# Decoder layer: self-attention, mLSTM cross-attention, and a top-two mixture of experts

A Trainium2 kernel in raw Bass, and a series of changes to it. Each change is traced through the code, then its result is given.

The kernel runs one decoder layer on 16 sequences of 128 tokens: softmax self-attention, an mLSTM cross-attention stage, a top-two router and tiled expert matmuls. Each engine has its own instruction stream, and counting semaphores order every hand-over between engines; most dependent steps on the vector engine go through `chain.link`. In the mLSTM stage six decay tiles are cycled: sync loads a tile, `decays`, `mask` and `weigh` work on it in place on the scalar, gpsimd and vector engines, and `weighted` multiplies it into `bank[n % 2]`, from which `keep_u` copies. A loop of quads from -1 to 3 overlaps the tiles of the next quad with normalising the current one into `xn_all` and with transposing and routing the quad before. Gpsimd applies gamma and beta to quads 0 to 2 and the vector engine to quad 3, each raising `xn_ready` once per quad.

## The inputs

The reference program's inputs, by name, type and shape:

~~~text
x: float32 [16, 128, 256]
ctx_1024: float32 [16, 128, 256]
L0_attn_Wq: float32 [256, 1024]
L0_attn_Wkv: float32 [256, 2048]
L0_attn_Wo: float32 [1024, 256]
L0_attn_bo: float32 [256]
L0_xattn_igate_kernel: float32 [768, 4]
L0_xattn_igate_bias: float32 [4]
L0_xattn_fgate_kernel: float32 [768, 4]
L0_xattn_fgate_bias: float32 [4]
L0_xattn_rms_scale: float32 [64]
L0_ffn_gamma: float32 [256]
L0_ffn_beta: float32 [256]
L0_ffn_Wr: float32 [256, 8]
L0_ffn_br: float32 [8]
L0_ffn_W1: float32 [8, 256, 1024]
L0_ffn_b1: float32 [8, 1024]
L0_ffn_W2: float32 [8, 1024, 256]
L0_ffn_b2: float32 [8, 256]
~~~

## The kernel

This version passes the check below. Parts that the changes do not touch are left out, as marked.

~~~python
from contextlib import ExitStack
import concourse.bass as bass
from concourse import mybir
F32 = mybir.dt.float32
F32R = mybir.dt.float32r
I32 = mybir.dt.int32
U32 = mybir.dt.uint32
ALU = mybir.AluOpType
ACT = mybir.ActivationFunctionType
AX = mybir.AxisListType
P = 128
LN_EPS = 1e-5
MLSTM_EPS = 1e-6
RMS_EPS = 1e-6
class Chain:
    def __init__(self, eng, sem):
        self.eng, self.sem, self.base, self.k = eng, sem, 0, 0
    def start(self, base):
        self.base, self.k = base, 0
    def link(self, ins):
        self.k += 1
        ins.then_inc(self.sem, 1)
        self.eng.wait_ge(self.sem, self.base + self.k)
def decoder_layer(nc, x, ctx, wq, wkv, wo, bo, ig_w, ig_b, fg_w, fg_b, rms, gamma, beta,
                  wr, br, w1, b1, w2, b2, out):
    B, S, D = x.shape
    INNER = wq.shape[1]
    HD = 64
    NH = INNER // HD
    KC = D // P
    PAIRS = B // 2
    HG = NH // 4
    STEPS = 2 * HG
    IC = INNER // P
    SCALE = float(HD) ** -0.5
    XH = ig_w.shape[1]
    E, _, F = w1.shape
    FC = F // P
    QUADS = B // 4
    N_TILES = (2 * B * S + E + E * (P - 1)) // P
    N_SLOTS = N_TILES * P
    MAX_E_TILES = B * S // P + 1
    assert S == P and D == 2 * P and NH == 16 and XH == 4 and XH * HD == D and N_TILES % 2 == 0
    es = ExitStack()
    with es:
        def sb(name, shape, dt=F32):
            return es.enter_context(nc.sbuf_tensor(name, shape, dt))
        def sem(name):
            return es.enter_context(nc.semaphore(name))
# ... lines 50 to 52 left out
        def over(area, base, name, words):
            return nc.alloc_sbuf_tensor_at(name, [P, words], F32R, offset=base + area)
        W_WORDS = KC * F + FC * D
# ... lines 56 to 84 left out
        def carve(area, n):
            v = area[:, off[0]:off[0] + n]
            off[0] += n
            return v
# ... lines 89 to 119 left out
        BH = B * XH
        gi, gf, logf, tln, cum, gdiff, gmax, ones_bh = [carve(work, S)[0:BH, :] for _ in range(8)]
        off[0] = 0
        BATCH_TILES = 6
# ... lines 124 to 131 left out
        ROUT = B * E
# ... lines 133 to 178 left out
        gates_dram = nc.dram_tensor("gates_dram", [2 * XH, B * S], F32, kind="Internal").ap()
        gmax_dram = nc.dram_tensor("gmax_dram", [BH, S], F32, kind="Internal").ap()
        xg_dram = nc.dram_tensor("xg_dram", [N_SLOTS, D], F32, kind="Internal").ap()
        y_dram = nc.dram_tensor("y_dram", [N_SLOTS, D], F32, kind="Internal").ap()
# ... lines 183 to 188 left out
        bank = [es.enter_context(nc.psum_tensor(f"bank{i}", [P, 512], F32)) for i in range(8)]
# ... lines 190 to 310 left out
        def fillers(s, more):
            own = {0: ([("q", 2)], [("k", 2)]), 1: ([("q", 3)], [("v", 1, 0)]), 2: ([("k", 3)], [("v", 0, 1)]),
                   3: ([("v", 1, 1)], []), 4: ([("o", 0, 0)], []), 6: ([], [("o", 1, 0), ("w", 0, 0)]),
                   7: ([("o", 0, 1)], [("w", 0, 1)])}.get(s, ([], []))
            nxt = {3: ([], [("x", 0), ("x", 1)]), 4: ([], [("q", 0)]), 5: ([("k", 0)], [("q", 1)]),
                   6: ([("k", 1)], []), 7: ([("v", 0, 0)], [])}.get(s, ([], [])) if more else ([], [])
            return own[0] + nxt[0], own[1] + nxt[1]
        TAIL = [("w", 1, 0), ("o", 1, 1), ("w", 1, 1)]
        def step(s):
            return s // 4, s // 2 % 2, s % 2
        def schedule(more):
            units = [u for s in range(STEPS) for part in fillers(s, more) for u in part] + TAIL
            return [u for u in units if u[0] != "w"]
        def los(units):
            return sum(u[0] in "xo" for u in units)
        FIRST = [("x", 0), ("x", 1), ("q", 0), ("q", 1), ("k", 0), ("k", 1), ("v", 0, 0)]
        N_FIRST, N_USES, N_LOS = len(FIRST), len(schedule(True)), los(schedule(True))
        assert N_USES % 2 == 0
        def ring(n):
            return ps_proj[(N_FIRST + n) % 2]
        block = es.enter_context(nc.Block())
        @block.sync
        def _(sp):
# ... lines 334 to 338 left out
            sp.dma_start(wo_raw, wo.rearrange("(c p) n -> p c n", p=P)).then_inc(wo_loaded, 16)
            sp.dma_start(bo_rep[:, :], bo[None, :].broadcast_to([P, D])).then_inc(bo_loaded, 16)
            sp.dma_start(xres[:, :, :], x.rearrange("b s d -> s b d")).then_inc(x_loaded, 16)
            for w, b, r in ((ig_w, ig_b, 0), (fg_w, fg_b, XH)):
                sp.dma_start(gw[:, :, r:r + XH], w.rearrange("(c p) n -> p c n", p=P)).then_inc(small_loaded, 16)
                sp.dma_start(gb[r:r + XH, :], b[:, None]).then_inc(small_loaded, 16)
            sp.dma_start(wr_sb[:, :, :], wr.rearrange("(c p) n -> p c n", p=P)).then_inc(small_loaded, 16)
            sp.dma_start(br_rep[:, :], br[None, :].broadcast_to([P, E])).then_inc(small_loaded, 16)
            sp.dma_start(rms_rep[:, :], rms[None, :].broadcast_to([P, HD])).then_inc(small_loaded, 16)
            sp.dma_start(gamma_rep, gamma[None, :].broadcast_to([P, D])).then_inc(gamma_loaded, 16)
            sp.dma_start(beta_rep, beta[None, :].broadcast_to([P, D])).then_inc(gamma_loaded, 16)
            sp.wait_ge(proj_done, 2)
            sp.dma_start(xs[:, :, :], x[2:4].rearrange("b s d -> s b d")).then_inc(xs_loaded, 16)
            X_POS = schedule(True).index(("x", 1)) + 1
# ... lines 353 to 357 left out
            ROW = N_SLOTS * D // P
# ... lines 359 to 365 left out
            def stage(p, par):
                sp.dma_start(x1s[par], xres[:, bass.ds(2 * p, 2), :]).then_inc(staged[par], 16)
                sp.dma_start(cs_[par], ctx[bass.ds(2 * p, 2)].rearrange("b s d -> s b d")).then_inc(staged[par], 16)
            def store_gates(p):
                sp.wait_ge(gates_ready, p + 1)
                sp.dma_start(gates_dram[:, bass.ds(2 * S * p, 2 * S)], gates).then_inc(gates_stored, 16)
# ... lines 372 to 389 left out
            for b in range(B):
                if b >= BATCH_TILES:
                    sp.wait_ge(u_done, b - BATCH_TILES + 1)
                sp.dma_start(tiles[b % BATCH_TILES], gm_v[b][None, :, :].broadcast_to([P, XH, S]))\
                    .then_inc(mrep_loaded[b % BATCH_TILES], 16)
            sp.wait_ge(xn_ready, QUADS)
            sp.dma_start(b1_rep, b1[None, :, :].broadcast_to([P, E, F])).then_inc(b1_loaded, 16)
            sp.wait_ge(scattered, 16 * 2 * B)
            for par in range(2):
# ... lines 399 to 402 left out
            def slots(j, par, more):
                if more:
                    sp.wait_ge(xgT_done, j + 3)
                    sp.dma_start(xg[par], xg_dram[bass.ds((j + 4) * P, P), :]).then_inc(xg_loaded[par], 16)
                sp.wait_ge(y_copied, j + 1)
                sp.dma_start(y_dram[bass.ds(j * P, P), :], ysb[par]).then_inc(y_stored[par], 16)
# ... lines 409 to 413 left out
            for q in range(QUADS):
                sp.wait_ge(out_ready, q + 1)
                sp.dma_start(out[4 * q:4 * q + 4].rearrange("b s d -> s b d"), xres[:, 4 * q:4 * q + 4, :])\
                    .then_inc(stored, 16)
            sp.wait_ge(stored, 16 * QUADS)
        @block.gpsimd
        def _(pool):
# ... lines 421 to 433 left out
            def load_weights(e, part):
                if part == 0:
                    pool.dma_start(w_raw[:, 0:KC * F].rearrange("p (c f) -> p c f", c=KC),
                                   w1[bass.ds(e, 1)].rearrange("e (c p) f -> p (e c) f", p=P))\
                        .then_inc(w_loaded[0], 16)
                else:
                    pool.dma_start(w_raw[:, KC * F:].rearrange("p (c n) -> p c n", c=FC),
                                   w2[bass.ds(e, 1)].rearrange("e (c p) n -> p (e c) n", p=P))\
                        .then_inc(w_loaded[1], 16)
# ... lines 443 to 463 left out
            for part in range(2):
                load_weights(0, part)
            for e in range(2):
                split_weights(e, e, True)
            def mask(n):
                pool.wait_ge(decay_done, n + 1)
                decay = tiles[n % BATCH_TILES]
                pool.affine_select(out=decay, in_=decay, compare_op=ALU.is_ge, fill=0.0, base=0,
                                   pattern=[[0, XH], [1, S]], channel_multiplier=-1).then_inc(masked, 1)
            def rstd_of(n):
                pool.wait_ge(var4_ready, n + 1)
                pool.tensor_tensor(rstd4[:, :], ve4[:, :], neghalf[:, 0:4], ALU.pow).then_inc(rstd4_ready, 1)
            pool.wait_ge(gamma_loaded, 32)
            for n in range(4):
                mask(n)
            for q in range(-1, QUADS):
                n = 4 * (q + 1)
                if q >= 0:
                    pool.wait_ge(sumsq_ready, q + 1)
                    pool.tensor_tensor(rsq[:, :], ssq[:, :], neghalf[:, :], ALU.pow).then_inc(rsq_ready, 1)
                    rstd_of(2 * q)
                    rstd_of(2 * q + 1)
                for b in range(n + 4, min(n + 8, B)):
                    mask(b)
                if 0 <= q < QUADS - 1:
                    xn4 = xn_all[:, 4 * q:4 * q + 4, :]
                    pool.wait_ge(xn_normed, q + 1)
                    pool.tensor_tensor(xn4, xn4, gamma_rep.unsqueeze(1).broadcast_to([P, 4, D]), ALU.mult)\
                        .then_inc(xn_scaled, 1)
                    pool.wait_ge(xn_scaled, q + 1)
                    pool.tensor_tensor(xn4, xn4, beta_rep.unsqueeze(1).broadcast_to([P, 4, D]), ALU.add)\
                        .then_inc(xn_ready, 1)
            pool.wait_ge(logits_read, QUADS)
            pool.iota(em8[:, :], [[1, E]], base=-E, channel_multiplier=0,
                      allow_small_or_imprecise_dtypes=True).then_inc(consts_ready, 1)
            pool.iota(io128[:, :], [[P, MAX_E_TILES]], base=0, channel_multiplier=0,
                      allow_small_or_imprecise_dtypes=True).then_inc(consts_ready, 1)
            pool.iota(iotile[:, :], [[1, N_TILES]], base=0, channel_multiplier=0,
                      allow_small_or_imprecise_dtypes=True).then_inc(consts_ready, 1)
            pool.memset(tri, 1.0).then_inc(tri_ready, 1)
            pool.memset(ones, 1.0).then_inc(tri_ready, 1)
            pool.wait_ge(tri_ready, 2)
            pool.affine_select(out=tri, in_=tri, compare_op=ALU.is_gt, fill=0.0, base=0, pattern=[[1, P]],
                               channel_multiplier=-1).then_inc(tri_ready, 1)
            pool.wait_ge(route_ready, 1)
            for b in range(B):
                for k in range(2):
                    pool.indirect_dma_start(xg_dram, bass.IndirectOffsetOnAxis(ap=slot[:, k, b:b + 1], axis=0),
                                            xn_all[:, b, :], None).then_inc(scattered, 16)
            def next_weights(e, z, more):
                pool.wait_ge(y_done, pool.value_load(tile_end[0:1, bass.ds(e - 2, 1)], min_val=1, max_val=N_TILES))
                split_weights(e, z, more)
# ... lines 516 to 524 left out
            for b in range(B):
                for k in range(2):
                    pool.indirect_dma_start(y_all[:, k, b, :], None, y_dram,
                                            bass.IndirectOffsetOnAxis(ap=slot[:, k, b:b + 1], axis=0))\
                        .then_inc(gathered[b // 4], 16)
            for q in range(QUADS):
                pool.wait_ge(var4_ready, 2 * QUADS + q + 1)
                pool.tensor_tensor(rstd4[:, :], ve4[:, :], neghalf[:, 0:4], ALU.pow).then_inc(rstd4_ready, 1)
        @block.tensor
        def _(pe):
            def three(out, l_hi, l_lo, r_hi, r_lo, start, stop):
                pe.matmul(out, l_hi, r_hi, start=start, stop=False)
                pe.matmul(out, l_hi, r_lo, start=False, stop=False)
                return pe.matmul(out, l_lo, r_hi, start=False, stop=stop)
            def unit(dst, kind, *a):
# ... lines 540 to 542 left out
                elif kind in "qk":
                    g, = a
                    hi, lo = (wq_hi, wq_lo) if kind == "q" else (wkv_hi, wkv_lo)
                    for j in range(2):
                        n = slice((2 * g + j) * P, (2 * g + j + 1) * P)
# ... lines 548 to 550 left out
                elif kind == "v":
                    b, half = a
                    t, n = slice(b * S, (b + 1) * S), slice(INNER + half * 512, INNER + (half + 1) * 512)
                    for c in range(KC):
                        last = three(dst[:, :], xT_hi[:, c, t], xT_lo[:, c, t], wkv_hi[:, c, n], wkv_lo[:, c, n],
                                     c == 0, c == KC - 1)
                else:
                    b, half = a
                    for c in range(4):
# ... lines 560 to 562 left out
            def scores(s):
                half, b, odd = step(s)
                r = HD * odd
                for h in range(4):
                    ch = 4 * half + h
                    last = pe.matmul(ps_score[s % 2][:, h * S:(h + 1) * S],
                                     qT[r:r + HD, ch, b * S:(b + 1) * S],
                                     kT[r:r + HD, ch, b * S:(b + 1) * S], start=True, stop=True)
                last.then_inc(scores_done, 1)
# ... lines 572 to 602 left out
                def copied(u):
                    pe.wait_ge(proj_copied, base + units.index(u) + 1)
# ... lines 605 to 647 left out
            def transposes(p, par):
                pe.wait_ge(staged[par], 16 * (p - par) + 32)
                for src, bk, done in zip((x1s[par], cs_[par]), pair_banks[par], (xT_done, ctxT_done)):
                    for c in range(KC):
                        for b in range(2):
                            last = pe.transpose(bk[:, (2 * c + b) * P:(2 * c + b + 1) * P],
                                                src[:, b, c * P:(c + 1) * P], ident[:, :])
                    last.then_inc(done, 1)
# ... lines 656 to 685 left out
            pe.wait_ge(aug_ready, 2)
            def weighted(n):
                pe.wait_ge(ct_done, n + 1)
                if n >= 2:
                    pe.wait_ge(u_copied, n - 1)
                for h in range(XH):
                    last = pe.matmul(bank[n % 2][:, h * (HD + 1):(h + 1) * (HD + 1)], tiles[n % BATCH_TILES][:, h, :],
                                     ctx_aug[:, n, h, :], start=True, stop=True)
                last.then_inc(u_done, 1)
            def xn_transposes(q):
                pe.wait_ge(xn_ready, q + 1)
                for c in range(KC):
                    for b in range(4):
                        last = pe.transpose(bank[2 + c][:, b * S:(b + 1) * S], xn_all[:, 4 * q + b, c * P:(c + 1) * P],
                                            ident[:, :])
                last.then_inc(xnT_done, 1)
            def logits(q):
                pe.wait_ge(xnT_copied, q + 1)
                for b in range(4):
                    for c in range(KC):
                        last = pe.matmul(bank[4][:, b * E:(b + 1) * E], xnT[:, c, b * S:(b + 1) * S], wr_sb[:, c, :],
                                         start=c == 0, stop=c == KC - 1)
                last.then_inc(logits_done, 1)
            for q in range(-1, QUADS):
                n = 4 * (q + 1)
                for b in range(n, min(n + 4, B)):
                    weighted(b)
                if q >= 1:
                    xn_transposes(q - 1)
                    logits(q - 1)
            xn_transposes(QUADS - 1)
            logits(QUADS - 1)
            pe.wait_ge(counts_in, 1)
            pe.wait_ge(tri_ready, 3)
            chosen = rt[7].rearrange("p b e -> p (b e)")
            pe.matmul(bank[0][:, 0:ROUT], tri, chosen, start=True, stop=True)
            pe.matmul(bank[1][:, 0:ROUT], ones, chosen, start=True, stop=True).then_inc(counts_out, 1)
            def slot_transposes(j, par):
                pe.wait_ge(xg_loaded[par], 8 * (j - par) + 16)
                for c in range(KC):
                    last = pe.transpose(bank[0][:, c * P:(c + 1) * P], xg[par][:, c * P:(c + 1) * P], ident[:, :])
                last.then_inc(xgT_done, 1)
            def hidden(j, par, half, e):
                if half == 0:
                    pe.wait_ge(xgT_split, j + 1)
                    pe.wait_ge(w_split, 2 * e + 1)
                if not isinstance(j, int) or j > 0:
                    pe.wait_ge(hid_biased, 2 * j + half - 1)
                z = e % 2
                for c in range(KC):
                    f = c * F + half * 512
                    hi, lo = w_pair[:, z, f:f + 512], w_pair[:, z, KC * F + f:KC * F + f + 512]
                    pe.matmul(bank[1 + half][:, :], xgT_hi[:, par, c, :], hi, start=c == 0, stop=False)
                    pe.matmul(bank[1 + half][:, :], xgT_hi[:, par, c, :], lo, start=False, stop=False)
                    last = pe.matmul(bank[1 + half][:, :], xgT_lo[:, par, c, :], hi, start=False, stop=c == KC - 1)
                last.then_inc(hid_done, 1)
            def hidden_transposes(j, par):
                for half in range(2):
                    pe.wait_ge(hid_biased, 2 * j + half + 1)
                    for c in range(4):
                        f = (4 * half + c) * P
                        last = pe.transpose(bank[3 + half][:, c * P:(c + 1) * P], hid[par][:, f:f + P], ident[:, :])
                    last.then_inc(hidT_done, 1)
            def expert_out(j, par, e):
# ... lines 750 to 752 left out
                for half in range(2):
                    pe.wait_ge(hidT_split, 2 * j + half + 1)
                    for c in range(4 * half, 4 * half + 4):
                        f = 2 * KC * F + 2 * c * D
                        both = (hidT_hi[:, par, c, :], w_pair[:, z, f:f + 2 * D], y[:, 0:2 * D])
                        one = (hidT_lo[:, par, c, :], w_pair[:, z, f:f + D], y[:, 0:D])
                        for l, r, o in ((both, one) if c < FC - 1 else (one, both)):
                            last = pe.matmul(o, l, r, start=c == 0 and l is both[0], stop=c == FC - 1 and l is both[0])
                last.then_inc(y_done, 1)
            def expert_of(j):
                return pe.value_load(tile_e[0:1, bass.ds(j, 1)], min_val=0, max_val=E - 1)
            def tile(j, par, ahead, e, e_next):
                if ahead >= 1:
                    hidden(j + 1, 1 - par, 0, e_next)
                hidden_transposes(j, par)
                if ahead >= 1:
                    hidden(j + 1, 1 - par, 1, e_next)
                if ahead >= 2:
                    pe.wait_ge(xgT_split, j + 2)
                    slot_transposes(j + 2, par)
                expert_out(j, par, e)
# ... lines 774 to 800 left out
        def _(act):
# ... lines 802 to 815 left out
            def exponentials(n, s):
                act.wait_ge(shifted, n + 1)
                nc.scalar.activation(probs[:, s % 2, :], probs[:, s % 2, :], ACT.Exp, scale=SCALE).then_inc(exp_done, 1)
# ... lines 819 to 857 left out
            act.wait_ge(tok_ready, 1)
            def decays(n):
                act.wait_ge(mrep_loaded[n % BATCH_TILES], 16 * (n // BATCH_TILES) + 16)
                tile = tiles[n % BATCH_TILES]
                for h in range(XH):
                    last = nc.scalar.activation(tile[:, h, :], tile[:, h, :], ACT.Exp,
                                                bias=g_tok[:, h * B + n:h * B + n + 1], scale=-1.0)
                last.then_inc(decay_done, 1)
            def router_copies(q):
                act.wait_ge(xnT_done, q + 1)
                for c in range(KC):
                    last = nc.scalar.copy(xnT[:, c, :], bank[2 + c][:, :])
                last.then_inc(xnT_copied, 1)
                act.wait_ge(logits_done, q + 1)
                nc.scalar.copy(lg_all[:, 4 * q:4 * q + 4, :], bank[4][:, 0:4 * E].rearrange("p (b e) -> p b e", b=4))\
                    .then_inc(logits_read, 1)
            def keep_u(n):
                act.wait_ge(u_done, n + 1)
                nc.scalar.copy(u_all[:, n, :], bank[n % 2][:, 0:XH * (HD + 1)]).then_inc(u_copied, 1)
            def squares(q):
                act.wait_ge(u_copied, 4 * q + 4)
                if q >= 1:
                    act.wait_ge(sumsq_ready, q)
                u4 = u_all[:, 4 * q:4 * q + 4, :].rearrange("p b (h e) -> p b h e", h=XH)
                nc.scalar.activation(sq.rearrange("p (b h e) -> p b h e", b=4, h=XH), u4[:, :, :, 0:HD], ACT.Square)\
                    .then_inc(sq_done, 1)
            for n in range(BATCH_TILES):
                decays(n)
            for q in range(-1, QUADS):
                n = 4 * (q + 1)
                if n < B:
                    for b in range(n, n + 4):
                        keep_u(b)
                    squares(q + 1)
                if q >= 1:
                    router_copies(q - 1)
                for b in range(n + BATCH_TILES, min(n + BATCH_TILES + 4, B)):
                    decays(b)
            router_copies(QUADS - 1)
            act.wait_ge(route_exp_in, 1)
            nc.scalar.activation(rt[1], rt[0], ACT.Exp).then_inc(route_exp_out, 1)
            def round_xg(j, par):
                act.wait_ge(xgT_done, j + 1)
                nc.scalar.copy(xgT_hi[:, par, :, :], bank[0][:, 0:KC * P].rearrange("p (c t) -> p c t", c=KC))\
                    .then_inc(xgT_rounded, 1)
            def relu(j, par):
                for half in range(2):
                    act.wait_ge(hidT_done, 2 * j + half + 1)
                    nc.scalar.activation(hidT_hi[:, par, 4 * half:4 * half + 4, :],
                                         bank[3 + half][:, :].rearrange("p (c t) -> p c t", c=4), ACT.Relu)\
                        .then_inc(hidT_rounded, 1)
            act.wait_ge(scattered, 16 * 2 * B)
            round_xg(0, 0)
            round_xg(1, 1)
            with act.Fori(0, N_TILES // 2 - 1) as t:
                for par in range(2):
                    relu(2 * t + par, par)
                    round_xg(2 * t + par + 2, par)
            relu(N_TILES - 2, 0)
            relu(N_TILES - 1, 1)
            for par in range(2):
                act.wait_ge(y_stored[par], 16 * (N_TILES // 2 + 1))
            act.dma_start(b2_sb, b2).then_inc(b2_loaded, 16)
            for g in range(QUADS):
                act.wait_ge(wgtT_done, g + 1)
                nc.scalar.copy(wgtT[:, 4 * g * S:4 * (g + 1) * S], bank[g % 2][0:E, :]).then_inc(wgtT_copied, 1)
        @block.vector
        def _(dve):
            chain = Chain(dve, dve_step)
            def soften(n, s):
                dve.wait_ge(scores_done, n + 1)
                sc = ps_score[s % 2][:, :].rearrange("p (h t) -> p h t", h=4)
                chain.link(nc.vector.tensor_reduce(mx[:, s % 2, :], sc, AX.X, ALU.max))
                m = mx[:, s % 2, :].unsqueeze(2).broadcast_to([P, 4, S])
                nc.vector.tensor_tensor(probs[:, s % 2, :].rearrange("p (h t) -> p h t", h=4), sc, m,
                                        ALU.subtract).then_inc(shifted, 1)
            def norm(n, s):
                half, b, odd = step(s)
                dve.wait_ge(pv_done, n + 1)
                pv = ps_pv[s % 2][:, 0:4 * (HD + 1)].rearrange("p (h e) -> p h e", h=4)
                chain.link(nc.vector.reciprocal(rsum[:, s % 2, :], pv[:, :, HD]))
                r = rsum[:, s % 2, :].unsqueeze(2).broadcast_to([P, 4, HD])
                o = o_sb[:, b, half * 512:(half + 1) * 512].rearrange("p (h z e) -> p h z e", h=4, z=2)[:, :, odd, :]
                nc.vector.tensor_tensor(o, pv[:, :, 0:HD], r, ALU.mult).then_inc(o_normed, 1)
            def rest(n, src, kind, *a):
                dve.wait_ge(proj_copied, n + 1)
                if kind == "x":
                    hi, lo = (t[:, :, a[0] * S:(a[0] + 1) * S] for t in (xT_hi, xT_lo))
                    i_ = src[:, 0:KC * P].rearrange("p (c t) -> p c t", c=KC)
                else:
                    hi, lo = (t[:, a[0], 4 * a[1]:4 * a[1] + 4, :] for t in (oT_hi, oT_lo))
                    i_ = src[:, :].rearrange("p (c t) -> p c t", c=4)
                dve.tensor_tensor(lo, i_, hi.bitcast(F32), ALU.subtract).then_inc(lo_done, 1)
            def read_wo(i, b):
                dve.wait_ge(wo_done, 2 * i + b + 1)
                nc.vector.tensor_tensor(yln[:, b, :], ps_wo[:, 0:D], bo_rep[:, :], ALU.add).then_inc(wo_read, 1)
            def moments(i, b):
                dve.wait_ge(wo_read, 2 * i + b + 2)
                chain.link(nc.vector.tensor_tensor(yln[:, b, :], yln[:, b, :], xres[:, 2 * i + b, :], ALU.add))
                chain.link(nc.vector.bn_stats(stats[:, b, :], yln[:, b, :]))
                dve.sem_inc(stats_seen, 1)
                chain.link(nc.vector.bn_aggr(mv[:, b, :], stats[:, b, :]))
            def normalise(i):
                nc.vector.tensor_scalar(ve[:, :], mv[:, :, 1], LN_EPS, None, ALU.add).then_inc(var_ready, 1)
                dve.wait_ge(rstd_ready, i + 1)
                for b in range(2):
                    last = nc.vector.tensor_scalar(xres[:, 2 * i + b, :], yln[:, b, :], mv[:, b, 0:1],
                                                   rstd[:, b:b + 1], ALU.subtract, ALU.mult)
                last.then_inc(x1_ready, 1)
            PER = 2 * STEPS + 6
# ... lines 968 to 1016 left out
            dve.wait_ge(gates_loaded, 32)
            chain.link(dve.tensor_scalar(logf, gf, -1.0, None, ALU.mult))
            dve.tensor_tensor(logf, logf, gf, ALU.min).then_inc(absf_done, 1)
            chain.link(dve.tensor_scalar(gf, gf, 0.0, None, ALU.min))
            dve.wait_ge(lnf_done, 1)
            chain.link(dve.tensor_tensor(logf, gf, tln, ALU.subtract))
            dve.wait_ge(aug_ready, 2)
            chain.link(dve.tensor_tensor_scan(cum, ones_bh, logf, 0.0, ALU.mult, ALU.add))
            chain.link(dve.tensor_tensor(gdiff, gi, cum, ALU.subtract))
            dve.tensor_tensor_scan(gmax, ones_bh, gdiff, -3.0e38, ALU.mult, ALU.max).then_inc(gmax_ready, 1)
            dve.wait_ge(gmax_ready, 1)
            dve.tensor_tensor(logf, cum, gmax, ALU.add).then_inc(m_ready, 1)
# ... lines 1029 to 1032 left out
            chain.link(dve.tensor_scalar(rms_rep[:, :], rms_rep[:, :], 1.0, None, ALU.add))
            rms1 = rms_rep[:, :].unsqueeze(1).broadcast_to([P, 16, HD])
            def weigh(n):
                dve.wait_ge(masked, n + 1)
                tile = tiles[n % BATCH_TILES]
                dve.scalar_tensor_tensor(tile, st_all[:, n, :, :], float(HD) ** -0.5, tile, ALU.mult, ALU.mult)\
                    .then_inc(ct_done, 1)
            def variance4(of):
                for b in range(4):
                    last = dve.bn_stats(stats4[:, b, :], of(b))
                chain.link(last)
                for b in range(4):
                    last = dve.bn_aggr(mv4[:, b, :], stats4[:, b, :])
                chain.link(last)
                dve.tensor_scalar(ve4[:, :], mv4[:, :, 1], LN_EPS, None, ALU.add).then_inc(var4_ready, 1)
            def normed4(n, of, to):
                dve.wait_ge(rstd4_ready, n + 1)
                for b in range(4):
                    last = dve.tensor_scalar(to(b), of(b), mv4[:, b, 0:1], rstd4[:, b:b + 1], ALU.subtract, ALU.mult)
                return last
            h4 = hq.rearrange("p (n e) -> p n e", e=HD)
            hb = hq.rearrange("p (b d) -> p b d", b=4)
            for q in range(-1, QUADS):
                n = 4 * (q + 1)
                four = slice(4 * q, 4 * q + 4)
                if q >= 0:
                    dve.wait_ge(u_copied, 4 * q + 4)
                    u4 = u_all[:, four, :].rearrange("p b (h e) -> p b h e", h=XH)
                    em4 = em_tok[:, :].rearrange("p (h b) -> p b h", b=B)[:, four, :]
                    d4 = den[:, :].rearrange("p (b h) -> p b h", b=4)
                    chain.link(dve.tensor_tensor(d4, u4[:, :, :, HD], em4, ALU.max))
                    chain.link(dve.tensor_scalar(den[:, :], den[:, :], MLSTM_EPS, None, ALU.add))
                    chain.link(dve.reciprocal(rden[:, :], den[:, :]))
                    dve.wait_ge(sq_done, q + 1)
                    chain.link(dve.tensor_reduce(ssq[:, :], sq.rearrange("p (n e) -> p n e", e=HD), AX.X, ALU.add))
                    chain.link(dve.scalar_tensor_tensor(ssq[:, :], ssq[:, :], 1.0 / HD, rden[:, :], ALU.mult, ALU.mult))
                    chain.link(dve.tensor_tensor(ssq[:, :], ssq[:, :], rden[:, :], ALU.mult))
                    dve.tensor_scalar(ssq[:, :], ssq[:, :], RMS_EPS, None, ALU.add).then_inc(sumsq_ready, 1)
                if n < B:
                    weigh(n)
                    weigh(n + 1)
                    weigh(n + 2)
                if q >= 0:
                    dve.wait_ge(rsq_ready, q + 1)
                    chain.link(dve.tensor_tensor(rden[:, :], rden[:, :], rsq[:, :], ALU.mult))
                    r4 = rden[:, :].rearrange("p (b h) -> p b h", b=4).unsqueeze(3).broadcast_to([P, 4, XH, HD])
                    chain.link(dve.tensor_tensor(hq.rearrange("p (b h e) -> p b h e", b=4, h=XH), u4[:, :, :, 0:HD],
                                                 r4, ALU.mult))
                    chain.link(dve.tensor_tensor(h4, h4, rms1, ALU.mult))
                    chain.link(dve.tensor_tensor(hb, hb, xres[:, four, :], ALU.add))
                    variance4(lambda b: hb[:, b, :])
                if n < B:
                    weigh(n + 3)
                if q >= 0:
                    chain.link(normed4(2 * q, lambda b: hb[:, b, :], lambda b: xres[:, 4 * q + b, :]))
                    variance4(lambda b: xres[:, 4 * q + b, :])
                    last = normed4(2 * q + 1, lambda b: xres[:, 4 * q + b, :], lambda b: xn_all[:, 4 * q + b, :])
                    if n < B:
                        last.then_inc(xn_normed, 1)
                    else:
                        chain.link(last)
                        xn4 = xn_all[:, four, :]
                        chain.link(dve.tensor_tensor(xn4, xn4, gamma_rep.unsqueeze(1).broadcast_to([P, 4, D]), ALU.mult))
                        dve.tensor_tensor(xn4, xn4, beta_rep.unsqueeze(1).broadcast_to([P, 4, D]), ALU.add)\
                            .then_inc(xn_ready, 1)
            def over_e(v):
                return v.unsqueeze(2).broadcast_to([P, B, E])
            def over_b(v):
                return v.unsqueeze(1).broadcast_to([P, B, E])
            dve.wait_ge(logits_read, QUADS)
            top, idx, tot, inv = (rsmall[:, k, :] for k in range(4))
            chain.link(dve.tensor_tensor(lg_all[:, :, :], lg_all[:, :, :], over_b(br_rep[:, :]), ALU.add))
            chain.link(dve.tensor_reduce(top, lg_all[:, :, :], AX.X, ALU.max))
            dve.tensor_tensor(rt[0], lg_all[:, :, :], over_e(top), ALU.subtract).then_inc(route_exp_in, 1)
            dve.wait_ge(route_exp_out, 1)
            chain.link(dve.tensor_reduce(tot, rt[1], AX.X, ALU.add))
            chain.link(dve.reciprocal(inv, tot))
            chain.link(dve.tensor_tensor(rt[1], rt[1], over_e(inv), ALU.mult))
            dve.wait_ge(consts_ready, 3)
            for k in range(2):
                sc_k, hot = score[:, k, :], rt[2 + k]
                chain.link(dve.tensor_reduce(sc_k, rt[1], AX.X, ALU.max))
                chain.link(dve.tensor_tensor(rt[4], rt[1], over_e(sc_k), ALU.is_equal))
                chain.link(dve.tensor_tensor(rt[4], rt[4], over_b(em8[:, :]), ALU.mult))
                chain.link(dve.tensor_reduce(idx, rt[4], AX.X, ALU.min))
                chain.link(dve.tensor_tensor(hot, over_b(em8[:, :]), over_e(idx), ALU.is_equal))
                if k == 0:
                    chain.link(dve.scalar_tensor_tensor(rt[1], hot, -2.0, rt[1], ALU.mult, ALU.add))
            dve.tensor_tensor(rt[7], rt[2], rt[3], ALU.add).then_inc(counts_in, 1)
            chain.link(dve.tensor_tensor(wgt[:, :, :], rt[2], over_e(score[:, 0, :]), ALU.mult))
            chain.link(dve.tensor_tensor(rt[4], rt[3], over_e(score[:, 1, :]), ALU.mult))
            chain.link(dve.tensor_tensor(wgt[:, :, :], wgt[:, :, :], rt[4], ALU.add))
            dve.wait_ge(counts_out, 1)
# ... lines 1126 to 1138 left out
            w_cnt = wide[:, 0:E * MAX_E_TILES].rearrange("p (e j) -> p e j", e=E)
            chain.link(dve.tensor_tensor(w_cnt, n1.unsqueeze(2).broadcast_to([P, E, MAX_E_TILES]),
                                         io128[:, :].unsqueeze(1).broadcast_to([P, E, MAX_E_TILES]), ALU.is_gt))
            chain.link(dve.tensor_reduce(tiles_e, w_cnt, AX.X, ALU.add))
            chain.link(dve.tensor_copy(ends, tiles_e))
# ... lines 1144 to 1150 left out
            w_tile = wide.rearrange("p (j e) -> p j e", e=E)
            chain.link(dve.tensor_tensor(w_tile, cur_e.unsqueeze(1).broadcast_to([P, N_TILES, E]),
                                         iotile[:, :].unsqueeze(2).broadcast_to([P, N_TILES, E]), ALU.is_le))
            chain.link(dve.tensor_reduce(tile_f[:, :], w_tile, AX.X, ALU.add))
            chain.link(dve.tensor_scalar(tile_e[:, :], tile_f[:, :], float(E - 1), None, ALU.min))
            chain.link(dve.tensor_copy(tile_end[:, :], cur_e))
            first = n1
            chain.link(dve.tensor_tensor(first, cur_e, tiles_e, ALU.subtract))
            chain.link(dve.tensor_scalar(first, first, float(P), None, ALU.mult))
            chain.link(dve.tensor_tensor(ends[0:E, :] if cur_e is ends2 else ends2[0:E, :], first[0:E, :],
                                         ident[0:E, 0:E], ALU.mult))
            chain.link(dve.tensor_reduce(zslot_f[:, :], (ends if cur_e is ends2 else ends2)[0:E, :], AX.X, ALU.add))
            chain.link(dve.tensor_copy(zslot[:, :], zslot_f[:, :]))
            chain.link(dve.tensor_tensor(before, before, over_b(first), ALU.add))
# ... lines 1165 to 1170 left out
            def bias(j, par, e, half):
                dve.wait_ge(hid_done, 2 * j + half + 1)
                dve.tensor_tensor(hid[par][:, half * 512:(half + 1) * 512], bank[1 + half][:, :],
                                  b1_rep[:, e, half * 512:(half + 1) * 512], ALU.add).then_inc(hid_biased, 1)
            def rows_out(j, par):
                dve.wait_ge(y_done, j + 1)
                dve.wait_ge(y_stored[par], 8 * (j - par) + 16)
                dve.tensor_reduce(ysb[par], bank[5 + par][:, :].rearrange("p (k n) -> p n k", k=2), AX.X, ALU.add)\
                    .then_inc(y_copied, 1)
            def expert_of(j):
                return dve.value_load(tile_e[0:1, bass.ds(j, 1)], min_val=0, max_val=E - 1)
# ... lines 1182 to 1186 left out
            def rest_xg(j, par):
                dve.wait_ge(xgT_rounded, j + 1)
                dve.tensor_tensor(xgT_lo[:, par, :, :], bank[0][:, 0:KC * P].rearrange("p (c t) -> p c t", c=KC),
                                  xgT_hi[:, par, :, :].bitcast(F32), ALU.subtract).then_inc(xgT_split, 1)
            def rest_hidden(j, par):
                for half in range(2):
                    dve.wait_ge(hidT_rounded, 2 * j + half + 1)
                    hi = hidT_hi[:, par, 4 * half:4 * half + 4, :].rearrange("p c t -> p (c t)")
                    lo = hidT_lo[:, par, 4 * half:4 * half + 4, :].rearrange("p c t -> p (c t)")
                    dve.scalar_tensor_tensor(lo, bank[3 + half][:, :], 0.0, hi.bitcast(F32), ALU.max, ALU.subtract)\
                        .then_inc(hidT_split, 1)
            def tile(j, par, ahead):
                if ahead >= 1:
                    e = expert_of(j + 1)
                    bias(j + 1, 1 - par, e, 0)
                rest_hidden(j, par)
                if ahead >= 1:
                    bias(j + 1, 1 - par, e, 1)
                if ahead >= 2:
                    rest_xg(j + 2, par)
                rows_out(j, par)
# ... lines 1208 to 1223 left out
            for q in range(QUADS):
# ... lines 1225 to 1227 left out
                for b in range(4 * q, 4 * q + 4):
                    dve.wait_ge(part_done, b + 1)
                    dve.scalar_tensor_tensor(zout[:, b % 4, :], y_all[:, 0, b, :], score[:, 0, b:b + 1],
                                             bank[3 + b % 4][:, 0:D], ALU.mult, ALU.add).then_inc(part_read, 1)
                    dve.wait_ge(part_read, b + 1)
                    chain.link(dve.scalar_tensor_tensor(zout[:, b % 4, :], y_all[:, 1, b, :], score[:, 1, b:b + 1],
# ... lines 1234 to 1237 left out
                variance4(lambda b: zout[:, b, :])
                normed4(2 * QUADS + q, lambda b: zout[:, b, :], lambda b: xres[:, 4 * q + b, :]).then_inc(out_ready, 1)
_INS = ['x', 'ctx_1024', 'L0_attn_Wq', 'L0_attn_Wkv', 'L0_attn_Wo', 'L0_attn_bo', 'L0_xattn_igate_kernel',
        'L0_xattn_igate_bias', 'L0_xattn_fgate_kernel', 'L0_xattn_fgate_bias', 'L0_xattn_rms_scale',
        'L0_ffn_gamma', 'L0_ffn_beta', 'L0_ffn_Wr', 'L0_ffn_br', 'L0_ffn_W1', 'L0_ffn_b1', 'L0_ffn_W2', 'L0_ffn_b2']
_OUTS = [((16, 128, 256), 'float32')]
def kernel(**inputs):
# ... lines 1245 to 1250 left out
    for name in _INS:
        a = _np.ascontiguousarray(inputs[name])
        arrays[f"in_{name}_dram"] = a
        args.append(nc.dram_tensor(f"in_{name}_dram", a.shape, _mybir.dt.from_np(a.dtype), kind="ExternalInput").ap())
    for i, (shape, dtype) in enumerate(_OUTS):
        dt = _mybir.dt.from_np(_np.dtype(dtype))
        args.append(nc.dram_tensor(f"out_{i}_dram", shape, dt, kind="ExternalOutput").ap())
# ... lines 1258 to 1262 left out
~~~

## The check

Each version is built for the chip and then run in the instruction-level simulator with its race detector on. The run must end, and the outputs must be finite and agree with the reference within bounds. A version can fail by a data race (a PSUM bank conflict among them), a semaphore race, a deadlock, NaN or inf, wrong values, a read of memory that it has not written, or a refusal by the build. The simulator fills memory that was never written with NaN and refuses most reads of bytes that still belong to an earlier tile.

## Change 1, to the kernel above

This one passes the check and is taken as given; some later changes start from it.

~~~diff
--- before.py
+++ after.py
@@ -485,7 +485,7 @@
                     rstd_of(2 * q + 1)
                 for b in range(n + 4, min(n + 8, B)):
                     mask(b)
-                if 0 <= q < QUADS - 1:
+                if q >= 0:
                     xn4 = xn_all[:, 4 * q:4 * q + 4, :]
                     pool.wait_ge(xn_normed, q + 1)
                     pool.tensor_tensor(xn4, xn4, gamma_rep.unsqueeze(1).broadcast_to([P, 4, D]), ALU.mult)\
@@ -885,13 +885,17 @@
                 decays(n)
             for q in range(-1, QUADS):
                 n = 4 * (q + 1)
-                if n < B:
-                    for b in range(n, n + 4):
-                        keep_u(b)
-                    squares(q + 1)
+                for b in range(n, min(n + 2, B)):
+                    keep_u(b)
                 if q >= 1:
                     router_copies(q - 1)
-                for b in range(n + BATCH_TILES, min(n + BATCH_TILES + 4, B)):
+                for b in range(n + BATCH_TILES, min(n + BATCH_TILES + 2, B)):
+                    decays(b)
+                if n < B:
+                    keep_u(n + 2)
+                    keep_u(n + 3)
+                    squares(q + 1)
+                for b in range(n + BATCH_TILES + 2, min(n + BATCH_TILES + 4, B)):
                     decays(b)
             router_copies(QUADS - 1)
             act.wait_ge(route_exp_in, 1)
@@ -1070,8 +1074,6 @@
                     dve.tensor_scalar(ssq[:, :], ssq[:, :], RMS_EPS, None, ALU.add).then_inc(sumsq_ready, 1)
                 if n < B:
                     weigh(n)
-                    weigh(n + 1)
-                    weigh(n + 2)
                 if q >= 0:
                     dve.wait_ge(rsq_ready, q + 1)
                     chain.link(dve.tensor_tensor(rden[:, :], rden[:, :], rsq[:, :], ALU.mult))
@@ -1082,19 +1084,17 @@
                     chain.link(dve.tensor_tensor(hb, hb, xres[:, four, :], ALU.add))
                     variance4(lambda b: hb[:, b, :])
                 if n < B:
-                    weigh(n + 3)
+                    weigh(n + 1)
                 if q >= 0:
                     chain.link(normed4(2 * q, lambda b: hb[:, b, :], lambda b: xres[:, 4 * q + b, :]))
                     variance4(lambda b: xres[:, 4 * q + b, :])
-                    last = normed4(2 * q + 1, lambda b: xres[:, 4 * q + b, :], lambda b: xn_all[:, 4 * q + b, :])
-                    if n < B:
-                        last.then_inc(xn_normed, 1)
-                    else:
-                        chain.link(last)
-                        xn4 = xn_all[:, four, :]
-                        chain.link(dve.tensor_tensor(xn4, xn4, gamma_rep.unsqueeze(1).broadcast_to([P, 4, D]), ALU.mult))
-                        dve.tensor_tensor(xn4, xn4, beta_rep.unsqueeze(1).broadcast_to([P, 4, D]), ALU.add)\
-                            .then_inc(xn_ready, 1)
+                if n < B:
+                    weigh(n + 2)
+                if q >= 0:
+                    normed4(2 * q + 1, lambda b: xres[:, 4 * q + b, :], lambda b: xn_all[:, 4 * q + b, :])\
+                        .then_inc(xn_normed, 1)
+                if n < B:
+                    weigh(n + 3)
             def over_e(v):
                 return v.unsqueeze(2).broadcast_to([P, B, E])
             def over_b(v):
~~~

## Change 2, to the kernel above

~~~diff
--- before.py
+++ after.py
@@ -485,7 +485,7 @@
                     rstd_of(2 * q + 1)
                 for b in range(n + 4, min(n + 8, B)):
                     mask(b)
-                if 0 <= q < QUADS - 1:
+                if q >= 0:
                     xn4 = xn_all[:, 4 * q:4 * q + 4, :]
                     pool.wait_ge(xn_normed, q + 1)
                     pool.tensor_tensor(xn4, xn4, gamma_rep.unsqueeze(1).broadcast_to([P, 4, D]), ALU.mult)\
~~~

The change makes gpsimd run the gamma and beta steps on `xn_all` for every quad from 0, including the last. Two things are to be checked: whether each quad of `xn_all` is scaled and shifted exactly once before `xn_transposes` reads it, and whether `xn_normed` is incremented once for every value that gpsimd waits for.

For quads 0, 1 and 2 the vector engine only normalises into `xn_all`, and gpsimd multiplies by `gamma_rep` and adds `beta_rep`. At `q` = 3 `n` is 16, so the vector engine takes its `else` branch and applies both itself, raising `xn_ready` to 4. Gpsimd's guard now admits the same quad. Quad 3 thus has two owners, a fault in itself, but gpsimd's multiply stands behind `pool.wait_ge(xn_normed, q + 1)`.

That wait asks for 4. The vector loop runs `last.then_inc(xn_normed, 1)` under `if n < B:`, which holds for `n` = 4, 8 and 12: three increments. Gpsimd stops there, so the second scaling is never issued.

The tensor engine still passes `xn_transposes(3)` and `logits(3)`, and `logits_read` reaches 4. The vector engine then needs `consts_ready` 3, which comes from three `pool.iota` calls behind gpsimd's blocked wait. `counts_in` stays 0 and holds the tensor engine; `scattered` never reaches 512, which holds sync and scalar. All five engines stand still.

Verdict: it deadlocks.

Result: the version deadlocked.

~~~text
DeadlockException: Deadlock detected!
simulate(): machine quiescent with 25 timeline(s) still parked — deadlock:
  core 0 I-1880: parked on SemWait { wait: SyncWait { sync_type: semaphore, id: 182, ant_name: Some("counts_in"), wait_mode: sem_ge_imm, wait_value: Some(1), wait_reg: None }, receive_overhead_ns: 12 }
  core 0 I-229: parked on SemWait { wait: SyncWait { sync_type: semaphore, id: 185, ant_name: Some("scattered"), wait_mode: sem_ge_imm, wait_value: Some(512), wait_reg: None }, receive_overhead_ns: 0 }
  core 0 I-3041: parked on SemWait { wait: SyncWait { sync_type: semaphore, id: 185, ant_name: Some("scattered"), wait_mode: sem_ge_imm, wait_value: Some(512), wait_reg: None }, receive_overhead_ns: 4 }
[cut]
~~~

## Change 3, on top of change 1

~~~diff
--- before.py
+++ after.py
@@ -708,11 +708,17 @@
                 last.then_inc(logits_done, 1)
             for q in range(-1, QUADS):
                 n = 4 * (q + 1)
-                for b in range(n, min(n + 4, B)):
-                    weighted(b)
+                if n < B:
+                    weighted(n)
+                    weighted(n + 1)
                 if q >= 1:
                     xn_transposes(q - 1)
+                if n < B:
+                    weighted(n + 2)
+                if q >= 1:
                     logits(q - 1)
+                if n < B:
+                    weighted(n + 3)
             xn_transposes(QUADS - 1)
             logits(QUADS - 1)
             pe.wait_ge(counts_in, 1)
@@ -885,17 +891,13 @@
                 decays(n)
             for q in range(-1, QUADS):
                 n = 4 * (q + 1)
-                for b in range(n, min(n + 2, B)):
-                    keep_u(b)
+                if n < B:
+                    for b in range(n, n + 4):
+                        keep_u(b)
+                    squares(q + 1)
                 if q >= 1:
                     router_copies(q - 1)
-                for b in range(n + BATCH_TILES, min(n + BATCH_TILES + 2, B)):
-                    decays(b)
-                if n < B:
-                    keep_u(n + 2)
-                    keep_u(n + 3)
-                    squares(q + 1)
-                for b in range(n + BATCH_TILES + 2, min(n + BATCH_TILES + 4, B)):
+                for b in range(n + BATCH_TILES, min(n + BATCH_TILES + 4, B)):
                     decays(b)
             router_copies(QUADS - 1)
             act.wait_ge(route_exp_in, 1)
@@ -1084,7 +1086,7 @@
                     chain.link(dve.tensor_tensor(hb, hb, xres[:, four, :], ALU.add))
                     variance4(lambda b: hb[:, b, :])
                 if n < B:
-                    weigh(n + 1)
+                    weigh(n + 3)
                 if q >= 0:
                     chain.link(normed4(2 * q, lambda b: hb[:, b, :], lambda b: xres[:, 4 * q + b, :]))
                     variance4(lambda b: xres[:, 4 * q + b, :])
~~~

The change places `xn_transposes` and `logits` between the tensor engine's `weighted` calls, puts the four `keep_u` calls and `squares` back before `router_copies`, and replaces `weigh(n + 1)` by `weigh(n + 3)`. Two things are to be checked: whether each tile is weighed exactly once before `weighted` reads it, and whether every `keep_u` before `router_copies(q - 1)` can finish before `logits(q - 1)` needs `xnT_copied`.

At `q` = -1 the vector engine issues `weigh(0)`, `weigh(3)`, `weigh(2)`, `weigh(3)`. Each reads and writes its `tile` in place. The second `weigh(3)` reads what the first wrote, and its only wait is `masked` 4, which was already met before the first. `weigh` raises `ct_done` without waiting on it, and no `chain.link` stands between. The Trainium skill, "VectorE: DVE Perf Modes", says the drain between vector operations does not make a same-engine read-after-write safe, and lists a semaphore among what does. The read is an unordered access: a data race. That page also measured one intervening operation as enough, but a chip would still compute wrongly: tile 3 is scaled twice and tile 1 never, while `weighted(1)` finds `ct_done` at 2.

At `q` = 1 `keep_u(11)` needs `u_done` 12 ahead of `router_copies(0)`. `weighted(11)`, which raises it, stands behind `logits(0)`, which needs `xnT_copied` 1 from `router_copies(0)`. This circle is a second fault; the race at `q` = -1 is met first.

Verdict: it fails with a data race.

Result: the version failed with a data race.

~~~text
RaceCondition: Single-core race (core 0)
READ(work) without proper synchronization with prior op WRITE(work) which is DVE instruction #433, but this READ is only synchronized with DVE instructions through #431.
Prior Instruction I-3487 : DVE TensorScalarPtr wait:S[masked]>=4 out=[dt.float32@work_set+1536:[[3072, 128], [1, 512]]] in=[dt.float32@arena2_set+1536:[[8192, 128], [1, 512]], 0.125, dt.float32@work_set+1536:[[3072, 128], [1, 512]]] op0=AluOpType.mult reverse0=False op1=AluOpType.mult reverse1=False apply_transpose=False is_tensor_scalar_addr=False is_scalar_tensor_tensor=True is_tensor_tensor_scan=False negate_second_output=False  update:S[ct_done]++1
[cut]
~~~

## Change 4, on top of change 1

~~~diff
--- before.py
+++ after.py
@@ -708,11 +708,17 @@
                 last.then_inc(logits_done, 1)
             for q in range(-1, QUADS):
                 n = 4 * (q + 1)
-                for b in range(n, min(n + 4, B)):
-                    weighted(b)
+                if n < B:
+                    weighted(n)
+                    weighted(n + 1)
                 if q >= 1:
                     xn_transposes(q - 1)
+                if n < B:
+                    weighted(n + 2)
+                if q >= 1:
                     logits(q - 1)
+                if n < B:
+                    weighted(n + 3)
             xn_transposes(QUADS - 1)
             logits(QUADS - 1)
             pe.wait_ge(counts_in, 1)
~~~

The change places `xn_transposes(q - 1)` and `logits(q - 1)` between the tensor engine's `weighted` calls for a quad. Two things are to be checked: whether the scalar engine can reach `router_copies(q - 1)` without a `u_done` count that comes only after `logits(q - 1)`, and whether `weighted(n + 2)` and `weighted(n + 3)` write `bank[n % 2]` only after `keep_u` has read it.

At `q` = 1 the tensor engine issues `weighted(8)`, `weighted(9)`, `xn_transposes(0)`, `weighted(10)`, `logits(0)`, `weighted(11)`. The scalar engine issues `keep_u(8)` and `keep_u(9)`, which need `u_done` 9 and 10, then `router_copies(0)`; `keep_u(10)` and `keep_u(11)` come after it. Both counts are raised ahead of `xn_transposes(0)`. `weighted(10)` needs `u_copied` 9 from `keep_u(8)` and `ct_done` 11 from `weigh(10)`, which needs `masked` 11 from gpsimd's `q` = 0 pass and `rstd4_ready` 3 from `rstd_of(2)`. None of these waits on `logits(0)`. At `q` = 2 the `keep_u` calls ahead of `router_copies(1)` likewise need `u_done` no higher than 14, raised by `weighted(13)`.

`weighted` runs `pe.wait_ge(u_copied, n - 1)` before its matmuls. For index 10 that is 9, so `keep_u(8)` has emptied `bank[0]`; for index 11 it is 10, so `keep_u(9)` has emptied `bank[1]`. The work placed between them writes `bank[2]` and `bank[3]` in the transposes and `bank[4]` in `logits`. Both banks are free when written.

Verdict: it passes the check.

Result: the version passed the check.

## Change 5, on top of change 4

~~~diff
--- before.py
+++ after.py
@@ -485,7 +485,7 @@
                     rstd_of(2 * q + 1)
                 for b in range(n + 4, min(n + 8, B)):
                     mask(b)
-                if q >= 0:
+                if 0 <= q < QUADS - 1:
                     xn4 = xn_all[:, 4 * q:4 * q + 4, :]
                     pool.wait_ge(xn_normed, q + 1)
                     pool.tensor_tensor(xn4, xn4, gamma_rep.unsqueeze(1).broadcast_to([P, 4, D]), ALU.mult)\
~~~

The change stops gpsimd's gamma and beta steps on `xn_all` before the last quad and leaves the vector engine as it is. Two things are to be checked: whether the last quad of `xn_all` is scaled and shifted on some engine before `xn_transposes` reads it, and whether `xn_ready` reaches `QUADS` for all of its waiters.

Gpsimd's guard now admits `q` = 0, 1 and 2, so `gamma_rep` and `beta_rep` are applied to sequences 0 to 11 of `xn_all`. At `q` = 3 the vector engine runs `normed4(2 * q + 1, ...)` into sequences 12 to 15 and raises `xn_normed` to 4. In the version it starts from, the vector loop has no gamma or beta step. The last quad is left normalised only, which would give wrong logits if it were read.

`xn_ready` is raised once per pass by gpsimd's `beta_rep` add: three times. `xn_transposes(3)` opens with `pe.wait_ge(xn_ready, q + 1)`, which asks for 4, so the tensor engine stops before any of the unscaled data is read. Sync stops at `sp.wait_ge(xn_ready, QUADS)`.

With `xnT_done` at 3, the scalar engine stops in `router_copies(3)`, which needs 4. `logits_read` therefore stays at 3, and gpsimd and the vector engine both stop at their waits for `logits_read` at `QUADS`. Gpsimd has already left the loop that raises `xn_ready`. Every engine is parked: a deadlock.

Verdict: it deadlocks.

Result: the version deadlocked.

~~~text
DeadlockException: Deadlock detected!
simulate(): machine quiescent with 56 timeline(s) still parked — deadlock:
  core 0 I-1858: parked on DeviceAcquire { device: Engine { engine: PE, component: WAIT_STAGE }, role: OTHER, parts: DeviceParts { mask: 65535, mode: 0 } }
  core 0 I-1858: parked on SemWait { wait: SyncWait { sync_type: semaphore, id: 173, ant_name: Some("xn_ready"), wait_mode: sem_ge_imm, wait_value: Some(4), wait_reg: None }, receive_overhead_ns: 29 }
  core 0 I-1859: parked on DeviceAcquire { device: Engine { engine: PE, component: WAIT_STAGE }, role: OTHER, parts: DeviceParts { mask: 65535, mode: 0 } }
  core 0 I-1860: parked on DeviceAcquire { device: Engine { engine: PE, component: WAIT_STAGE }, role: OTHER, parts: DeviceParts { mask: 65535, mode: 0 } }
[cut]
~~~

## Change 6, on top of change 4

~~~diff
--- before.py
+++ after.py
@@ -485,7 +485,7 @@
                     rstd_of(2 * q + 1)
                 for b in range(n + 4, min(n + 8, B)):
                     mask(b)
-                if q >= 0:
+                if 0 <= q < QUADS - 1:
                     xn4 = xn_all[:, 4 * q:4 * q + 4, :]
                     pool.wait_ge(xn_normed, q + 1)
                     pool.tensor_tensor(xn4, xn4, gamma_rep.unsqueeze(1).broadcast_to([P, 4, D]), ALU.mult)\
@@ -1080,6 +1080,8 @@
                     dve.tensor_scalar(ssq[:, :], ssq[:, :], RMS_EPS, None, ALU.add).then_inc(sumsq_ready, 1)
                 if n < B:
                     weigh(n)
+                    weigh(n + 1)
+                    weigh(n + 2)
                 if q >= 0:
                     dve.wait_ge(rsq_ready, q + 1)
                     chain.link(dve.tensor_tensor(rden[:, :], rden[:, :], rsq[:, :], ALU.mult))
@@ -1090,17 +1092,19 @@
                     chain.link(dve.tensor_tensor(hb, hb, xres[:, four, :], ALU.add))
                     variance4(lambda b: hb[:, b, :])
                 if n < B:
-                    weigh(n + 1)
+                    weigh(n + 3)
                 if q >= 0:
                     chain.link(normed4(2 * q, lambda b: hb[:, b, :], lambda b: xres[:, 4 * q + b, :]))
                     variance4(lambda b: xres[:, 4 * q + b, :])
-                if n < B:
-                    weigh(n + 2)
-                if q >= 0:
-                    normed4(2 * q + 1, lambda b: xres[:, 4 * q + b, :], lambda b: xn_all[:, 4 * q + b, :])\
-                        .then_inc(xn_normed, 1)
-                if n < B:
-                    weigh(n + 3)
+                    last = normed4(2 * q + 1, lambda b: xres[:, 4 * q + b, :], lambda b: xn_all[:, 4 * q + b, :])
+                    if n < B:
+                        last.then_inc(xn_normed, 1)
+                    else:
+                        chain.link(last)
+                        xn4 = xn_all[:, four, :]
+                        chain.link(dve.tensor_tensor(xn4, xn4, gamma_rep.unsqueeze(1).broadcast_to([P, 4, D]), ALU.mult))
+                        dve.tensor_tensor(xn4, xn4, beta_rep.unsqueeze(1).broadcast_to([P, 4, D]), ALU.add)\
+                            .then_inc(xn_ready, 1)
             def over_e(v):
                 return v.unsqueeze(2).broadcast_to([P, B, E])
             def over_b(v):
~~~

The change returns the last quad's gamma and beta work to the vector engine and two more of each quad's `weigh` calls to before the `rsq_ready` wait, keeping the interleaved tensor and scalar orders. Two things are to be checked: whether `masked` can reach the counts of the earlier `weigh` calls under the split `decays` order, and whether `xn_ready` gets exactly one increment per quad from gpsimd and vector together.

The vector engine now issues `weigh(8)` to `weigh(10)` before its wait for `rsq_ready` 2, needing `masked` 11. Gpsimd issues masks 8 to 11 at `q` = 0, and they need `decay_done` up to 12; the last `keep_u` ahead of `decays(11)` is `keep_u(5)`. For `weigh(12)` to `weigh(14)`, `masked` 15 comes from gpsimd's `q` = 1 pass and needs `decays(14)`, which follows `router_copies(0)`. That copy needs `xn_transposes(0)` and `logits(0)`; the tensor calls ahead of them go up to `weighted(10)`, fed by `weigh(10)` one quad earlier. At `q` = 0, `weigh(6)` needs `decays(6)`, directly behind `keep_u(1)`. Every count is reachable.

Gpsimd raises `xn_ready` at `q` = 0, 1 and 2, matching `xn_normed` raised at `n` = 4, 8 and 12. At `n` = 16 the vector engine scales, shifts and raises it once: 4 in all. Its raise follows `rstd4_ready` 8, from a gpsimd operation behind the third beta add. The Trainium skill, "GPSIMD Engine Reference", has each core finish its share before starting the next instruction, so the counts arrive in quad order.

Verdict: it passes the check.

Result: the version passed the check.

## Change 7, to the kernel above

~~~diff
--- before.py
+++ after.py
@@ -485,7 +485,7 @@
                     rstd_of(2 * q + 1)
                 for b in range(n + 4, min(n + 8, B)):
                     mask(b)
-                if 0 <= q < QUADS - 1:
+                if q >= 0:
                     xn4 = xn_all[:, 4 * q:4 * q + 4, :]
                     pool.wait_ge(xn_normed, q + 1)
                     pool.tensor_tensor(xn4, xn4, gamma_rep.unsqueeze(1).broadcast_to([P, 4, D]), ALU.mult)\
@@ -708,11 +708,17 @@
                 last.then_inc(logits_done, 1)
             for q in range(-1, QUADS):
                 n = 4 * (q + 1)
-                for b in range(n, min(n + 4, B)):
-                    weighted(b)
+                if n < B:
+                    weighted(n)
+                    weighted(n + 1)
                 if q >= 1:
                     xn_transposes(q - 1)
+                if n < B:
+                    weighted(n + 2)
+                if q >= 1:
                     logits(q - 1)
+                if n < B:
+                    weighted(n + 3)
             xn_transposes(QUADS - 1)
             logits(QUADS - 1)
             pe.wait_ge(counts_in, 1)
@@ -1082,7 +1088,7 @@
                     chain.link(dve.tensor_tensor(hb, hb, xres[:, four, :], ALU.add))
                     variance4(lambda b: hb[:, b, :])
                 if n < B:
-                    weigh(n + 3)
+                    weigh(n + 1)
                 if q >= 0:
                     chain.link(normed4(2 * q, lambda b: hb[:, b, :], lambda b: xres[:, 4 * q + b, :]))
                     variance4(lambda b: xres[:, 4 * q + b, :])
~~~

The change extends gpsimd's gamma and beta steps to the last quad, places `xn_transposes` and `logits` between the `weighted` calls, and replaces `weigh(n + 3)` by `weigh(n + 1)`. Two things are to be checked: whether the `keep_u` calls before `router_copies(q - 1)` can finish before `logits(q - 1)` needs `xnT_copied`, and whether each tile is weighed exactly once before `weighted` reads it.

At `q` = 1 the scalar engine issues `keep_u(8)` to `keep_u(11)` and then `router_copies(0)`. `keep_u(11)` needs `u_done` 12 from `weighted(11)`, which now stands behind `logits(0)`; that waits for `xnT_copied` 1 from `router_copies(0)`. This circle would stop the kernel, but it lies at `q` = 1.

At `q` = -1 the vector engine issues `weigh(0)`, `weigh(1)`, `weigh(2)`, `weigh(1)`. The last call reads the tile that the second wrote in place. Its only wait, `masked` 2, was met before the second call, and neither a `ct_done` wait nor a `chain.link` stands between. The Trainium skill, "VectorE: DVE Perf Modes", denies that the drain makes a same-engine read-after-write safe, so this read is a data race, met before the circle. One intervening operation hid the hazard in that page's measurements, yet a chip would still scale tile 1 twice and leave tile 3 unweighed.

A third fault lies later still: gpsimd at `q` = 3 waits for `xn_normed` 4, while `if n < B:` allows three increments.

Verdict: it fails with a data race.

Result: the version failed with a data race.

~~~text
RaceCondition: Single-core race (core 0)
READ(work) without proper synchronization with prior op WRITE(work) which is DVE instruction #433, but this READ is only synchronized with DVE instructions through #431.
Prior Instruction I-3487 : DVE TensorScalarPtr wait:S[masked]>=2 out=[dt.float32@work_set+512:[[3072, 128], [1, 512]]] in=[dt.float32@arena2_set+512:[[8192, 128], [1, 512]], 0.125, dt.float32@work_set+512:[[3072, 128], [1, 512]]] op0=AluOpType.mult reverse0=False op1=AluOpType.mult reverse1=False apply_transpose=False is_tensor_scalar_addr=False is_scalar_tensor_tensor=True is_tensor_tensor_scan=False negate_second_output=False  update:S[ct_done]++1
[cut]
~~~
